# A change to a kernel

A Trainium2 kernel in raw Bass. Each change is traced through the code before it is run; then its result is given, and at the end why.

## The inputs

From the reference program:

~~~python
kernel_name = 'mk_xattn_seq_d2_seqx_r4_f9a3ee'
~~~

The reference program's inputs, by name, type and shape:

~~~text
x: float32 [128, 128, 256]
ctx_1024: float32 [128, 128, 256]
mask_1x1xSxS2_fk1: float32 [1, 1, 128, 128]
mask_Bx1x1xS2_fk0: float32 [128, 1, 1, 128]
L0_xattn_mask: float32 [256, 256]
L0_xattn_wq: float32 [128, 16, 3]
L0_xattn_wk: float32 [128, 16, 3]
L0_xattn_wv: float32 [128, 16, 3]
L0_xattn_gamma: float32 [128]
L0_xattn_beta: float32 [128]
L1_xattn_mha1_wq: float32 [256, 256]
L1_xattn_mha1_bq: float32 [256]
L1_xattn_mha1_wk: float32 [256, 256]
L1_xattn_mha1_bk: float32 [256]
L1_xattn_mha1_wv: float32 [256, 256]
L1_xattn_mha1_bv: float32 [256]
L1_xattn_mha1_wo: float32 [256, 256]
L1_xattn_mha1_bo: float32 [256]
L1_xattn_mha2_wq: float32 [256, 256]
L1_xattn_mha2_bq: float32 [256]
L1_xattn_mha2_wk: float32 [256, 256]
L1_xattn_mha2_bk: float32 [256]
L1_xattn_mha2_wv: float32 [256, 256]
L1_xattn_mha2_bv: float32 [256]
L1_xattn_mha2_wo: float32 [256, 256]
L1_xattn_mha2_bo: float32 [256]
L1_xattn_ffn_w1: float32 [256, 1024]
L1_xattn_ffn_b1: float32 [1024]
L1_xattn_ffn_w2: float32 [1024, 256]
L1_xattn_ffn_b2: float32 [256]
L1_xattn_ln1_g: float32 [256]
L1_xattn_ln1_b: float32 [256]
L1_xattn_ln2_g: float32 [256]
L1_xattn_ln2_b: float32 [256]
L1_xattn_ln3_g: float32 [256]
L1_xattn_ln3_b: float32 [256]
~~~

## The kernel

This version passes the check below. Parts that the changes do not touch are left out, as marked.

~~~python
from contextlib import ExitStack
import concourse.bass as bass
from concourse import mybir
F32 = mybir.dt.float32
BF16 = mybir.dt.bfloat16
ALU = mybir.AluOpType
ACT = mybir.ActivationFunctionType
P = 128
D = 16
TILES = 4
TOK = TILES * P
CHUNKS = 16
HI, MID, LO = range(3)
SLOTS = [(HI, HI), (HI, MID), (HI, LO), (MID, HI), (MID, MID), (LO, HI)]
STACK = len(SLOTS) * D
STACKED = STACK + 3
# ... lines 17 to 23 stand in the diff
        self.u = 2 * k + par
    def plus(self, n):
        at = self.par + n
        return Unit(self.k + at // 2, at % 2)
    def number(self):
        return self.u if isinstance(self.u, int) else None
def wait_sp(sp, sem, value, passed):
    if isinstance(value, int):
        wait(sp, sem, value)
    else:
        wait_apart(sp, sem, value, passed)
def wait(eng, sem, value):
    if isinstance(value, int) and value <= 0:
        return
    eng.wait_ge(sem, value)
def wait_apart(eng, sem, value, passed):
    eng.wait_ge(sem, value).then_inc(passed, 1)
def iterations(eng, n, before, after, body):
    assert n % 2 == 0
    first = 1
    last = max(n // 2 - (before + 1) // 2, first)
    for t in range(-before, 2 * first):
        body(Unit(t // 2, t % 2))
    if last > first:
        with eng.Fori(first, last) as k:
            body(Unit(k, 0))
# ... lines 50 to 55 stand in the diff
def reset(nc, sems):
    with nc.Block() as block:
        @block.gpsimd
        def _(pool):
            for s in sems:
                pool.sem_clear(s)
def constants(nc, top, l0, io, c):
    def sb(name, shape, dt=F32):
        c[name] = top.enter_context(nc.sbuf_tensor(name, shape, dt))
        return c[name]
# ... lines 66 to 68 left out
    L = io["x"].shape[2]
    LT = L // P
    NB = io["x"].shape[0]
    F = io["ffn_w1"].shape[1]
    ident = sb("ident", [P, P])
    identb = sb("identb", [P, P], BF16)
# ... lines 75 to 86 left out
    conv = {n: sb_l0(f"conv_{n}", [P, 3, P]) for n in "qkv"}
# ... lines 88 to 92 left out
    with ExitStack() as ctx:
        dense = {n: ctx.enter_context(nc.sbuf_tensor(f"dense_{n}", [P, 3, P], F32)) for n in "qk"}
        pad = ctx.enter_context(nc.sbuf_tensor("pad_rows", [P, P], F32))
        wo = {m: ctx.enter_context(nc.sbuf_tensor(f"setup_wo_{m}", [P, 2, L], F32)) for m in ("mha1", "mha2")}
# ... lines 97 to 103 left out
        turned = top.enter_context(nc.semaphore("masks_turned"))
# ... lines 105 to 179 left out
def attention(nc, top, c, io, phase):
    conv = phase == 0
    name = ("l0", "mha1", "mha2")[phase]
    H = 8 if conv else 16
    QUADS = H // 4
    KT = 2 if conv else 1
    BU = TILES // KT
# ... lines 187 to 200 stand in the diff
        sems = []
        def sem(n):
            sems.append(ctx.enter_context(nc.semaphore(f"{name}_{n}")))
            return sems[-1]
        if conv:
            x_pad = sb("x_pad", [P, 2, BU, L + 2])
            c_pad = sb("c_pad", [P, 2, BU, L + 2])
        else:
            xin = sb("xin", [P, 2, 2, TOK])
        if phase == 2:
            craw = sb("craw", [P, 2, TILES, L])
            cin = sb("cin", [P, 2, 2, TOK])
            pmask = sb("pmask", [P, 2, TILES, P])
        if not conv:
            wq, wk, wv, wo = (sb(n, [P, 2, L]) for n in ("wq", "wk", "wv", "wo"))
# ... lines 216 to 228 stand in the diff
        merged = sb("merged", [P, H * D])
        merged_t = sb("merged_t", [P, 2, P])
# ... lines 231 to 236 left out
        bank = [ctx.enter_context(nc.psum_tensor(f"{name}_bank{i}", [P, 512], F32)) for i in range(8)]
        work, sbank, tbank, pvbank, fbank = bank[0:2], bank[2:4], bank[4:6], bank[6], bank[7]
        const_ready, ones_ready = sem("const_ready"), sem("ones_ready")
        passed = {e: sem(f"passed_{e}") for e in ("pe", "act", "dve", "pool", "sp")}
        weights = sem("weights")
        xin_ld = [sem(f"xin_ld{i}") for i in range(2)]
        resid_ld = [sem(f"resid_ld{i}") for i in range(2)]
        pmask_ld = [sem(f"pmask_ld{i}") for i in range(2)]
# ... lines 245 to 259 stand in the diff
        turn_mm, recip_done, merged_done = sem("turn_mm"), sem("recip_done"), sem("merged_done")
        mt_mm, mt_out = sem("mt_mm"), sem("mt_out")
        out_mm = sem("out_mm")
# ... lines 263 to 269 stand in the diff
            c_units = io["ctx"].rearrange("(u b) c l -> u c b l", b=BU)
            out_rows = io["x1"].rearrange("(u b) s d -> u s b d", b=BU)
            out_cols = io["x1t"].rearrange("(u b) k p s -> u p (b k) s", b=BU)
# ... lines 273 to 275 left out
        else:
            src_t, src, dst, dst_t = (("x1t", "x1", "o1", "o1t"), ("o1t", "o1", "o2", "o2t"))[phase - 1]
# ... lines 278 to 280 left out
            out_rows = io[dst].rearrange("(u b) s d -> u s b d", b=BU)
            out_cols = io[dst_t].rearrange("(u b) k p s -> u p k b s", b=BU)
            bo = c[f"{name}_bo"]
# ... lines 284 to 313 stand in the diff
        block = running.enter_context(nc.Block())
        @block.sync
        def _(sp):
            if not conv:
# ... lines 318 to 325 stand in the diff
                else:
                    for kt in range(2):
                        sp.dma_start(xin[:, u.par, kt, :].rearrange("p (b s) -> p b s", b=BU),
                                     xt_units[u.u][:, kt]).then_inc(xin_ld[u.par], 16)
# ... lines 330 to 335 left out
            def load_resid(u):
                if conv:
                    wait_sp(sp, turn_mm, TILES * (u.u - 1), passed["sp"])
                else:
                    wait_sp(sp, z_done, TILES * (u.u - 1), passed["sp"])
                sp.dma_start(resid[:, u.par, :].rearrange("p (b d) -> p b d", b=BU),
# ... lines 342 to 359 stand in the diff
                else:
                    for kt in range(2):
                        sp.dma_start(out_cols[u.u][:, kt],
# ... lines 363 to 379 left out
        @block.tensor
        def _(pe):
# ... lines 382 to 492 stand in the diff
                mm.then_inc(att_pv, 1)
# ... lines 494 to 500 stand in the diff
                    mm = nc.tensor.transpose(fbank[:, q * P:(q + 1) * P], heads_out[:, j % 2, q * P:(q + 1) * P],
                                             c["ident"][:, :])
                if conv:
                    mm = nc.tensor.transpose(fbank[:, 2 * P:3 * P], resid[:, u.par, j * P:(j + 1) * P], c["ident"][:, :])
                mm.then_inc(turn_mm, 1)
            def turn_merged(u, j):
                pe.wait_ge(merged_done, TILES * u.u + j + 1)
                for a in range(2):
                    mm = nc.tensor.transpose(fbank[:, a * P:(a + 1) * P], merged[:, a * P:(a + 1) * P], c["ident"][:, :])
                mm.then_inc(mt_mm, 1)
            def output_step(u, j):
                pe.wait_ge(mt_out, TILES * u.u + j + 1)
# ... lines 513 to 550 stand in the diff
                        pv_step(t, i)
# ... lines 552 to 589 stand in the diff
                    wait_apart(act, att_mm, CHUNKS * u.u + i + 1, passed["act"])
                else:
                    act.wait_ge(att_masked, CHUNKS * u.u + i + 1)
                if phase == 2:
                    b = TILES * u.u + ATT[i][0]
                    ins = nc.scalar.activation(probs[:, i % 4, :], tbank[i % 2][:, :], ACT.Exp,
                                               bias=c["pad_bias"][:, bass.ds(b, 1)])
                else:
                    ins = nc.scalar.activation(probs[:, i % 4, :], tbank[i % 2][:, :], ACT.Exp)
                ins.then_inc(att_exp, 1)
# ... lines 600 to 638 stand in the diff
        @block.vector
        def _(dve):
            nc.vector.memset(vals[:, :, :, :, D:32], 0.0).then_inc(max_step, 1)
            dve.wait_ge(max_step, 1)
            nc.vector.memset(vals[:, :, :, :, D:D + 1], 1.0).then_inc(const_ready, 1)
# ... lines 644 to 647 left out
            def max_of(u, i):
                j, h0 = SCO[i]
                if phase == 2 and i == 0:
                    dve.wait_ge(pmask_ready, u.u + 1)
                wait(dve, score_max, CHUNKS * u.u + i - 1)
                wait_apart(dve, score_mm, CHUNKS * u.u + i + 1, passed["dve"])
# ... lines 654 to 676 stand in the diff
                if conv:
                    l0 = (j % 2) * P
                    mask = c["mask0t"][:, kt, l0:l0 + P]
                else:
                    mask = c["mask1t"][:, :]
                bank_ = tbank[i % 2][:, :].rearrange("p (s l) -> p s l", s=4)
                nc.vector.tensor_tensor(bank_, bank_, mask.unsqueeze(1).to_broadcast([P, 4, P]), ALU.add
                                        ).then_inc(att_masked, 1)
            def merge(u, j):
                n = TILES * u.u + j
                heads = fbank[:, 0:QUADS * P].rearrange("p (h e) -> p h e", e=32)
                dve.wait_ge(turn_mm, n + 1)
                nc.vector.reciprocal(recips[:, :].unsqueeze(2), heads[:, :, D:D + 1]).then_inc(recip_done, 1)
                dve.wait_ge(recip_done, n + 1)
                nc.vector.tensor_tensor(merged[:, :].rearrange("p (h d) -> p h d", d=D), heads[:, :, 0:D],
                                        recips[:, :].unsqueeze(2).to_broadcast([P, H, D]), ALU.mult
                                        ).then_inc(merged_done, 1)
# ... lines 694 to 700 stand in the diff
                    ins = nc.vector.tensor_tensor(z[:, r, :], fbank[:, 2 * P:3 * P], merged[:, :], ALU.add)
# ... lines 702 to 713 left out
            def normalise(u, j):
                n = TILES * u.u + j
                r = j % 2
                dve.wait_ge(rstd_done, n + 1)
                nc.vector.tensor_scalar(z[:, r, :], z[:, r, :], moments[:, r, 0:1], rstd[:, r, 0:1],
# ... lines 719 to 743 stand in the diff
            def pad_edges(u):
                wait_apart(pool, xin_ld[u.par], 16 * XIN_LOADS * (u.k + 1), passed["pool"])
                for buf in (x_pad, c_pad):
                    ins = nc.gpsimd.tensor_copy(buf[:, u.par, :, 0:L + 2:L + 1], buf[:, u.par, :, 2:L:L - 3])
                ins.then_inc(padded, 1)
# ... lines 749 to 753 left out
            def scale_pmask(u):
                wait_apart(pool, pmask_ld[u.par], 16 * (u.k + 1), passed["pool"])
                m = pmask[:, u.par, :, :]
# ... lines 757 to 763 stand in the diff
                n = HALVES * u.u + i
                rest = yproj[:, i % 2, :]
                pool.wait_ge(mid_done, n + 1)
                nc.gpsimd.tensor_tensor(parts[:, u.par, i, LO, :], rest, parts[:, u.par, i, MID, :], ALU.subtract
                                        ).then_inc(split_done, 1)
            def power(u, j):
                n = TILES * u.u + j
                r = j % 2
                pool.wait_ge(var_done, n + 1)
                nc.gpsimd.tensor_tensor(rstd[:, r, :], moments[:, r, 1:2], c["minus_half"][:, :], ALU.pow
                                        ).then_inc(rstd_done, 1)
            def affine(u, j):
# ... lines 776 to 780 left out
                nc.gpsimd.tensor_tensor(row, z[:, j % 2, :], ln_g[:, 0:W], ALU.mult).then_inc(scaled, 1)
                pool.wait_ge(scaled, n + 1)
                nc.gpsimd.tensor_tensor(row, row, ln_b[:, 0:W], ALU.add).then_inc(y_done, 1)
            def body(t):
# ... lines 785 to 804 stand in the diff
        reset(nc, sems)
def feed_forward(nc, top, c, io):
    NB, _, L = io["x"].shape
    F = io["ffn_w1"].shape[1]
    FT = F // P
    N = NB // TILES
    EPS = 1e-6
    with ExitStack() as ctx:
        def sb(n, shape, dt=F32):
            return ctx.enter_context(nc.sbuf_tensor(f"ffn_{n}", shape, dt))
        def sem(n):
            return ctx.enter_context(nc.semaphore(f"ffn_{n}"))
        w1, w2 = sb("w1", [P, 2, F]), sb("w2", [P, FT, L])
        xin = sb("xin", [P, 2, 2, TOK])
# ... lines 819 to 823 left out
        hbank = [ctx.enter_context(nc.psum_tensor(f"ffn_h{i}", [P, 512], F32)) for i in range(4)]
        obank = [ctx.enter_context(nc.psum_tensor(f"ffn_o{i}", [P, 512], F32)) for i in range(4)]
        weights = sem("weights")
        xin_ld = [sem(f"xin_ld{i}") for i in range(2)]
# ... lines 828 to 831 left out
        z_done, stats_done, moments_done, var_done, rstd_done = (
            sem("z_done"), sem("stats_done"), sem("moments_done"), sem("var_done"), sem("rstd_done"))
        normed, scaled, y_done = sem("normed"), sem("scaled"), sem("y_done")
        passed, passed_sp = sem("passed_dve"), sem("passed_sp")
# ... lines 836 to 971 left out
    NB, S, L = arrays["in_x"].shape
# ... lines 973 to 979 left out
~~~

## The check

Each version is built for the chip and then run in the instruction-level simulator with its race detector on. The run must end, and the outputs must be finite and agree with the reference within bounds. A version can fail by a data race, a semaphore race, a deadlock, NaN or inf, wrong values, a read of memory that it has not written, or a refusal by the build. The simulator fills memory that was never written with NaN and refuses most reads of bytes that still belong to an earlier tile. The race detector takes semaphore waits and drains, with what follows from them, as order. Queue order serves between TensorE's matmuls and transposes, except in the row-tile case below; on another engine it does not order a compute instruction's write after an earlier compute instruction's read, whatever the distance. It also counts as data races, when nothing orders them, two engines on one PSUM bank and 32-partition quadrant, reads included; two matmuls from different row tiles of one tiling mode into one bank and quadrant; and two Pool instructions in which different Q7 cores both read or both write the same 16 partitions, the cores being counted from each operand's start partition. A wait on an engine's compute instruction covers its earlier compute instructions. Most reads of SBUF or PSUM bytes last written under another tensor's name are refused, padding included.

## Change 1, to the kernel above

~~~diff
--- before.py
+++ after.py
@@ -17,7 +17,23 @@
 MASKED = -1.0e9
 LOWEST = -3.0e38
 PV_LAG = 2
-F_AT = (7, 8, 9, 11, 8, 10)
+FINISH = ({"turn": 6, "merge": 7, "norm": 7, "normalise": 9},
+          {"turn": 6, "merge": 7, "turn_merged": 7, "output": 8, "norm": 9, "normalise": 11})
+SCORE_SLOTS = ([5 + i * 13 // 15 for i in range(CHUNKS)], [6 + i * 12 // 15 for i in range(CHUNKS)],
+               [6 + i * 12 // 15 for i in range(CHUNKS)])
+WORK = (
+    [((0,), "values", 1, 0), ((1,), "values", 1, 1), ((2,), "turn_y", -1, 2), ((4,), "max", 0, 1),
+     ((6,), "turn_y", -1, 3), ((7, 8), "project", 2, 0), ((9, 10), "project", 2, 1), ((10,), "turn_y", 0, 0),
+     ((13,), "max", 1, 0), ((14,), "turn_y", 0, 1)],
+    [((0,), "values", 1, 0), ((2,), "values", 1, 1), ((4,), "turn_y", -1, 2), ((4,), "max", 0, 1),
+     ((5,), "project", 2, 0), ((7,), "project", 2, 1), ((8,), "turn_y", -1, 3),
+     ((9,), "project", 2, 2), ((11,), "project", 2, 3), ((12,), "turn_y", 0, 0), ((14,), "max", 1, 0),
+     ((15,), "turn_y", 0, 1)],
+    [((0,), "values", 1, 0), ((2,), "values", 1, 1), ((3,), "context", 2, 0), ((4,), "turn_y", -1, 2),
+     ((4,), "max", 0, 1), ((5,), "project", 2, 0), ((6,), "context", 2, 1), ((7,), "project", 2, 1),
+     ((8,), "turn_y", -1, 3), ((9,), "project", 2, 2), ((11,), "project", 2, 3), ((12,), "turn_y", 0, 0),
+     ((14,), "max", 1, 0), ((15,), "turn_y", 0, 1)],
+)
 class Unit:
     def __init__(self, k, par):
         self.k, self.par = k, par
@@ -50,6 +66,24 @@
             body(Unit(k, 1))
     for t in range(2 * last, n + after):
         body(Unit(t // 2, t % 2))
+class WorkBanks:
+    def __init__(self, uses, n):
+        self.uses, self.n = uses, n
+        self.at = {(what, step): (i, off) for i, (_, what, off, step) in enumerate(uses)}
+        assert len(uses) % 2 == 0
+    def bank(self, what, step):
+        return self.at[what, step][0] % 2
+    def before(self, t, place):
+        if t.number() is None:
+            return len(self.uses) * t.u + place + self.before(Unit(1, 0), 0) - 2 * len(self.uses)
+        return sum(0 <= i + off < self.n for i in range(-3, t.u + 1)
+                   for p, (_, _, off, _) in enumerate(self.uses) if i < t.u or p < place)
+    def number(self, u, what, step):
+        place, off = self.at[what, step]
+        return self.before(u.plus(-off), place)
+    def in_slot(self, t, slot):
+        return [(t.plus(off), what, step, slots.index(slot), len(slots))
+                for slots, what, off, step in self.uses if slot in slots and exists(t.plus(off), self.n)]
 def exists(unit, n):
     at = unit.number()
     return at is None or 0 <= at < n
@@ -187,14 +221,13 @@
     N = io["x"].shape[0] // BU
     GROUPS = H // 8
     HALVES = 2 * GROUPS
-    VSTEPS = 1 if conv else 2
+    VSTEPS = 2
     W = P if conv else 2 * P
     SCALE = 8.0 ** -0.5 if conv else float(D) ** -0.5
     EPS = 1e-5 if conv else 1e-6
     L = io["x"].shape[2]
     KEYS = KT * P
     SH = 512 // KEYS
-    TT = P // 1
     with ExitStack() as ctx:
         def sb(n, shape, dt=F32):
             return ctx.enter_context(nc.sbuf_tensor(f"{name}_{n}", shape, dt))
@@ -216,13 +249,13 @@
         resid = sb("resid", [P, 2, TILES * W])
         yproj = sb("yproj", [P, 2, TOK])
         parts = sb("parts", [P, 2, HALVES, 3, TOK], BF16)
-        stack = sb("stack", [P, 2, 2, H, TOK], BF16)
+        stack = sb("stack", [P, 2, 2 * H, TOK], BF16)
         vals = sb("vals", [P, 2, TILES, H, 32])
         junk = sb("junk", [P, 2, 512], BF16)
         maxes = sb("maxes", [P, TILES, H])
         max_rest = sb("max_rest", [P, TILES, H])
         max_parts = sb("max_parts", [P, TILES, 3, H], BF16)
-        max_rows = sb("max_rows", [3 * H, TOK], BF16)
+        max_rows = sb("max_rows", [3 * H, 2 * P], BF16)
         probs = sb("probs", [P, 4, 512])
         heads_out = sb("heads_out", [P, 2, QUADS * P])
         recips = sb("recips", [P, H])
@@ -245,15 +278,12 @@
         padded = sem("padded")
         pmask_ready = sem("pmask_ready")
         resid_ready = sem("resid_ready")
-        ctx_mm, ctx_out = sem("ctx_mm"), sem("ctx_out")
-        proj_mm, proj_out = sem("proj_mm"), sem("proj_out")
+        work_mm, work_out = sem("work_mm"), sem("work_out")
         mid_done = sem("mid_done")
         rest_step, split_done = sem("rest_step"), sem("split_done")
-        val_mm, val_out = sem("val_mm"), sem("val_out")
-        stack_in = [[sem(f"stack_in{p}{g}") for g in range(GROUPS)] for p in range(2)]
+        stack_in = [sem(f"stack_in{p}") for p in range(2)]
         score_mm, score_max = sem("score_mm"), sem("score_max")
         max_step, max_split = sem("max_step"), sem("max_split")
-        max_mm, max_out = sem("max_mm"), sem("max_out")
         max_in = [sem(f"max_in{i}") for i in range(2)]
         att_mm, att_masked, att_exp, att_pv = sem("att_mm"), sem("att_masked"), sem("att_exp"), sem("att_pv")
         heads_done = sem("heads_done")
@@ -263,7 +293,6 @@
         z_done, stats_done, moments_done, var_done, rstd_done = (
             sem("z_done"), sem("stats_done"), sem("moments_done"), sem("var_done"), sem("rstd_done"))
         normed, scaled, y_done = sem("normed"), sem("scaled"), sem("y_done")
-        yt_mm, yt_out = sem("yt_mm"), sem("yt_out")
         stored = [sem(f"stored{i}") for i in range(2)]
         if conv:
             x_units = io["x"].rearrange("(u b) c l -> u c b l", b=BU)
@@ -284,30 +313,41 @@
             ln_g, ln_b, ln_gc, ln_bc = (c[f"ln{phase}_{n}"] for n in ("g", "b", "gc", "bc"))
         mask2_units = io["mask2"].rearrange("(u b) i j m -> u (b i j m)", b=TILES) if phase == 2 else None
         XIN_LOADS = 2 if conv else (2 if phase == 1 else 3)
-        HALF_SIDE = [(g, side) for g in range(GROUPS) for side in range(2)]
+        HALF_SIDE = [(g, side) for side in range(2) for g in range(GROUPS)]
+        FILLS = [(s, pair[0], (0, 1)) for s, pair in enumerate(SLOTS) if conv and pair[0] == pair[1]]
+        FILLS += [(s, pair[side], (side,)) for s, pair in enumerate(SLOTS) for side in range(2)
+                  if not (conv and pair[0] == pair[1])]
+        def place(side, h):
+            return 2 * h + side if conv else H * side + 2 * (h % 8) + h // 8
+        def side_of(sides):
+            if len(sides) == 2:
+                return slice(0, 2 * H)
+            return slice(sides[0], 2 * H, 2) if conv else slice(H * sides[0], H * sides[0] + H)
         def att_chunks():
             return [(j, q, kt) for j in range(TILES) for q in range(QUADS) for kt in range(KT)]
-        def score_chunks():
-            return [(j, h) for g in range(GROUPS) for j in range(TILES) for h in range(8 * g, 8 * g + 8, SH)]
-        ATT, SCO = att_chunks(), score_chunks()
+        ATT = att_chunks()
+        SCO = [(j, h) for j in range(TILES) for h in range(0, H, SH)]
         assert len(ATT) == len(SCO) == CHUNKS
-        SCORE_SLOT = [5 + i // 2 for i in range(CHUNKS)]
-        MAX_SLOT = 14
-        NORM_STEP = 4 if conv else 5
-        V_SLOT = range(VSTEPS)
-        C_SLOT = [2, 3]
-        P_SLOT = [4, 5, 7, 9] if not conv else [2, 4]
-        def finish_at(slot, step):
-            for off in (0, -1):
-                for j in range(TILES):
-                    if 4 * j + F_AT[step] == slot - 16 * off:
-                        return off, j
-            return None
-        def all_finish(n, t, slot, step):
-            at = finish_at(slot, step)
-            if at and exists(t.plus(at[0]), n):
-                return t.plus(at[0]), at[1]
-            return None
+        SCORE_SLOT, finish = SCORE_SLOTS[phase], FINISH[not conv]
+        banks = WorkBanks(WORK[phase], N)
+        P_SLOT = [slots[-1] for slots, what, _, _ in WORK[phase] if what == "project"]
+        def scores_in(t, slot):
+            return [(t.plus(off), i) for off in (0, 1) for i in range(CHUNKS)
+                    if SCORE_SLOT[i] == slot + 16 * (1 - off) and exists(t.plus(off), N)]
+        def splits_in(t, slot):
+            return [(t.plus(off), half) for off in (0, 1) for half in range(2)
+                    if SCORE_SLOT[8 * half + 7] + 1 == slot + 16 * (1 - off) and exists(t.plus(off), N)]
+        def finish_in(t, slot, step):
+            return [(t.plus(off), j) for off in (0, -1) for j in range(TILES)
+                    if 4 * j + finish[step] == slot - 16 * off and exists(t.plus(off), N)]
+        PV_RING = 4 // QUADS
+        def pv_col(j):
+            return (j % PV_RING) * QUADS * P
+        def work_count(u, what, step):
+            return banks.number(u, what, step) + 1
+        def turned(u, j, back=0):
+            v, i = u.plus((j - back) // TILES), (j - back) % TILES
+            return work_count(v, "turn_y", i) if exists(v, N) else 0
         def projected(u, i):
             return HALVES * u.u + i + 1
         running = ExitStack()
@@ -318,8 +358,8 @@
                 for t, n in ((wq, "wq"), (wk, "wk"), (wv, "wv"), (wo, "wo")):
                     sp.dma_start(t[:, :, :], io[f"{name}_{n}"].rearrange("(k p) n -> p k n", p=P)).then_inc(weights, 16)
             def load(u):
-                wait_sp(sp, proj_mm, projected(u.plus(-2), HALVES - 1), passed["sp"])
-                wait_sp(sp, val_mm, VSTEPS * (u.u - 1), passed["sp"])
+                if exists(u.plus(-2), N):
+                    wait_sp(sp, work_mm, work_count(u.plus(-2), "values", VSTEPS - 1), passed["sp"])
                 if conv:
                     sp.dma_start(x_pad[:, u.par, :, 1:L + 1], x_units[u.u]).then_inc(xin_ld[u.par], 16)
                     sp.dma_start(c_pad[:, u.par, :, 1:L + 1], c_units[u.u]).then_inc(xin_ld[u.par], 16)
@@ -342,18 +382,18 @@
                              res_units[u.u]).then_inc(resid_ld[u.par], 16)
             def fill_stack(u):
                 wait_sp(sp, att_mm, CHUNKS * (u.u - 1), passed["sp"])
-                for i, (g, side) in enumerate(HALF_SIDE):
-                    wait_sp(sp, split_done, projected(u, i), passed["sp"])
-                    for s, pair in enumerate(SLOTS):
-                        sp.dma_start(stack[s * D:(s + 1) * D, u.par, side, 8 * g:8 * g + 8, :],
-                                     parts[:, u.par, i, pair[side], :]).then_inc(stack_in[u.par][g], 16)
+                wait_sp(sp, split_done, projected(u, HALVES - 1), passed["sp"])
+                for s, part, sides in FILLS:
+                    sp.dma_start(stack[s * D:(s + 1) * D, u.par, side_of(sides), :],
+                                 parts[:, u.par, GROUPS * sides[0]:GROUPS * (sides[-1] + 1), part, :]
+                                 ).then_inc(stack_in[u.par], 16)
             def store(u):
                 wait_sp(sp, y_done, TILES * (u.u + 1), passed["sp"])
                 if conv:
                     sp.dma_start(out_cols[u.u], y[:, u.par, :, :]).then_inc(stored[u.par], 16)
                 else:
                     sp.dma_start(out_rows[u.u], y[:, u.par, :, :]).then_inc(stored[u.par], 16)
-                wait_sp(sp, yt_out, TILES * (u.u + 1), passed["sp"])
+                wait_sp(sp, work_out, turned(u, TILES - 1), passed["sp"])
                 if conv:
                     sp.dma_start(out_rows[u.u], y_t[:, u.par, :].rearrange("p (b d) -> p b d", b=BU)
                                  ).then_inc(stored[u.par], 16)
@@ -382,111 +422,91 @@
             if not conv:
                 pe.wait_ge(weights, 16 * 4)
             pe.wait_ge(const_ready, 1)
-            def context_step(u, i):
+            def context_step(u, i, bank_):
                 if i == 0:
                     pe.wait_ge(xin_ld[u.par], 16 * XIN_LOADS * (u.k + 1))
-                wait(pe, val_out, VSTEPS * (u.u - 1) + i + 1 if not isinstance(u.u, int) or u.u >= 1 else 0)
                 for j in range(TILES):
-                    mm = nc.tensor.transpose(work[i][:, j * P:(j + 1) * P], craw[:, u.par, j, i * P:(i + 1) * P],
+                    mm = nc.tensor.transpose(bank_[:, j * P:(j + 1) * P], craw[:, u.par, j, i * P:(i + 1) * P],
                                              c["ident"][:, :])
-                mm.then_inc(ctx_mm, 1)
-            def project_step(u, i):
+                mm.then_inc(work_mm, 1)
+            def project_step(u, i, bank_, piece, pieces):
                 g, side = HALF_SIDE[i]
-                if i == 0:
+                if piece == 0:
+                    if i == 0 and conv:
+                        pe.wait_ge(padded, u.u + 1)
+                    elif i == 0 and phase == 1:
+                        pe.wait_ge(xin_ld[u.par], 16 * XIN_LOADS * (u.k + 1))
+                    elif side == 1 and g == 0 and phase == 2:
+                        pe.wait_ge(work_out, work_count(u, "context", 1))
+                taps = 3 if conv else 2
+                for tap in range(taps * piece // pieces, taps * (piece + 1) // pieces):
                     if conv:
-                        pe.wait_ge(padded, u.u + 1)
-                    elif phase == 1:
-                        pe.wait_ge(xin_ld[u.par], 16 * XIN_LOADS * (u.k + 1))
-                if i >= 2:
-                    pe.wait_ge(proj_out, projected(u, i - 2))
-                elif phase == 2:
-                    pe.wait_ge(ctx_out, 2 * u.u + i + 1)
-                    if i == 0:
-                        pe.wait_ge(ctx_out, 2 * u.u + 2)
-                elif phase == 1:
-                    wait(pe, val_out, VSTEPS * (u.u - 1) + i + 1 if u.number() != 0 else 0)
-                elif i == 0:
-                    wait(pe, val_out, u.u)
-                else:
-                    wait(pe, max_out, u.u - 1)
-                if conv:
-                    src = (x_pad, c_pad)[side]
-                    for tap in range(3):
-                        mm = nc.tensor.matmul(work[i % 2][:, :].rearrange("p (b l) -> p b l", b=BU),
-                                              c["conv"]["qk"[side]][:, tap, :], src[:, u.par, :, tap:tap + L],
-                                              start=(tap == 0), stop=(tap == 2))
-                else:
-                    w = (wq, wk)[side]
-                    src = cin if phase == 2 and side == 1 else xin
-                    for kt in range(2):
-                        mm = nc.tensor.matmul(work[i % 2][:, :], w[:, kt, g * P:(g + 1) * P], src[:, u.par, kt, :],
-                                              start=(kt == 0), stop=(kt == 1))
-                mm.then_inc(proj_mm, 1)
-            def value_step(u, i):
-                if conv:
-                    pe.wait_ge(proj_out, projected(u, 0))
-                    for j in range(TILES):
+                        mm = nc.tensor.matmul(bank_[:, :].rearrange("p (b l) -> p b l", b=BU),
+                                              c["conv"]["qk"[side]][:, tap, :],
+                                              (x_pad, c_pad)[side][:, u.par, :, tap:tap + L],
+                                              start=(tap == 0), stop=(tap == taps - 1))
+                    else:
+                        src = cin if phase == 2 and side == 1 else xin
+                        mm = nc.tensor.matmul(bank_[:, :], (wq, wk)[side][:, tap, g * P:(g + 1) * P],
+                                              src[:, u.par, tap, :], start=(tap == 0), stop=(tap == taps - 1))
+                if piece == pieces - 1:
+                    mm.then_inc(work_mm, 1)
+            def value_step(u, i, bank_):
+                for j in range(2):
+                    if conv:
                         for tap in range(3):
-                            at = (j % 2) * P + tap
-                            mm = nc.tensor.matmul(work[0][:, j * P:(j + 1) * P], c_pad[:, u.par, j // 2, at:at + P],
+                            at = j * P + tap
+                            mm = nc.tensor.matmul(bank_[:, j * P:(j + 1) * P], c_pad[:, u.par, i, at:at + P],
                                                   c["conv"]["v"][:, tap, :], start=(tap == 0), stop=(tap == 2))
-                else:
-                    pe.wait_ge(proj_out, projected(u, 2 + i))
-                    if i == 1:
-                        wait(pe, max_out, u.u)
-                    src = cin if phase == 2 else xin
-                    for j in range(2):
-                        tile = 2 * i + j
+                    else:
+                        at = (2 * i + j) * P
                         for kt in range(2):
-                            mm = nc.tensor.matmul(work[i][:, j * L:(j + 1) * L], src[:, u.par, kt, tile * P:(tile + 1) * P],
+                            mm = nc.tensor.matmul(bank_[:, j * L:(j + 1) * L],
+                                                  (cin if phase == 2 else xin)[:, u.par, kt, at:at + P],
                                                   wv[:, kt, :], start=(kt == 0), stop=(kt == 1))
-                mm.then_inc(val_mm, 1)
+                mm.then_inc(work_mm, 1)
             def score_step(u, i):
                 j, h0 = SCO[i]
-                if j == 0 and h0 % 8 == 0:
-                    g = h0 // 8
-                    pe.wait_ge(stack_in[u.par][g], 16 * 2 * len(SLOTS) * (u.k + 1))
+                if i == 0:
+                    pe.wait_ge(stack_in[u.par], 16 * len(FILLS) * (u.k + 1))
                 wait(pe, score_max, CHUNKS * u.u + i - 1)
                 first = (j // KT) * KT * P
                 for s in range(SH):
+                    h = h0 + s
                     mm = nc.tensor.matmul(sbank[i % 2][:, s * KEYS:(s + 1) * KEYS],
-                                          stack[0:STACK, u.par, 0, h0 + s, j * P:(j + 1) * P],
-                                          stack[0:STACK, u.par, 1, h0 + s, first:first + KEYS], start=True, stop=True)
+                                          stack[0:STACK, u.par, place(0, h), j * P:(j + 1) * P],
+                                          stack[0:STACK, u.par, place(1, h), first:first + KEYS], start=True, stop=True)
                 mm.then_inc(score_mm, 1)
-            def max_turn(u):
-                if exists(u.plus(1), N):
-                    pe.wait_ge(proj_out, projected(u.plus(1), HALVES - 1))
-                elif not conv:
-                    pe.wait_ge(val_out, VSTEPS * (u.u + 1))
-                else:
-                    wait(pe, max_out, u.u)
-                wait_apart(pe, max_split, u.u + 1, passed["pe"])
-                for j in range(TILES):
-                    mm = nc.tensor.transpose(work[1][0:3 * H, j * 64:(j + 1) * 64].bitcast(BF16),
-                                             max_parts[:, j, :, :].rearrange("p a h -> p (a h)"), c["identb"][:, :])
-                mm.then_inc(max_mm, 1)
+            def max_turn(u, half, bank_):
+                wait_apart(pe, max_split, 2 * u.u + half + 1, passed["pe"])
+                for j in range(2):
+                    mm = nc.tensor.transpose(bank_[0:3 * H, j * 64:(j + 1) * 64].bitcast(BF16),
+                                             max_parts[:, 2 * half + j, :, :].rearrange("p a h -> p (a h)"),
+                                             c["identb"][:, :])
+                mm.then_inc(work_mm, 1)
             def attend_step(u, i):
                 j, q, kt = ATT[i]
-                if i == 0:
-                    pe.wait_ge(max_in[u.par], 16 * (u.k + 1))
-                    if u.number() == 0:
+                if i % 8 == 0:
+                    pe.wait_ge(max_in[i // 8], 16 * (u.u + 1))
+                    if u.number() == 0 and i == 0:
                         pe.wait_ge(ones_ready, 2)
                 wait(pe, att_exp, CHUNKS * u.u + i - 1)
                 key = ((j // KT) * KT + kt) * P
                 for s in range(4):
                     h = 4 * q + s
-                    mm = nc.tensor.matmul(tbank[i % 2][:, s * P:(s + 1) * P], stack[0:STACKED, u.par, 1, h, key:key + P],
-                                          stack[0:STACKED, u.par, 0, h, j * P:(j + 1) * P], start=True, stop=True)
+                    mm = nc.tensor.matmul(tbank[i % 2][:, s * P:(s + 1) * P],
+                                          stack[0:STACKED, u.par, place(1, h), key:key + P],
+                                          stack[0:STACKED, u.par, place(0, h), j * P:(j + 1) * P], start=True, stop=True)
                 mm.then_inc(att_mm, 1)
             def pv_step(u, i):
                 j, q, kt = ATT[i]
                 if i == 0:
-                    pe.wait_ge(val_out, VSTEPS * (u.u + 1))
+                    pe.wait_ge(work_out, work_count(u, "values", VSTEPS - 1))
                 if i % 4 == 0:
-                    wait(pe, heads_done, TILES * u.u + j)
+                    wait(pe, heads_done, TILES * u.u + j + 1 - PV_RING)
                 pe.wait_ge(att_exp, CHUNKS * u.u + i + 1)
                 for s in range(4):
-                    mm = nc.tensor.matmul(pvbank[32 * s:32 * s + 32, q * P:(q + 1) * P],
+                    mm = nc.tensor.matmul(pvbank[32 * s:32 * s + 32, pv_col(j) + q * P:pv_col(j) + (q + 1) * P],
                                           vals[:, u.par, (j // KT) * KT + kt, 4 * q + s, :],
                                           probs[:, i % 4, s * P:(s + 1) * P], start=(kt == 0), stop=(kt == KT - 1),
                                           tile_position=(0, 32 * s))
@@ -494,7 +514,7 @@
             def turn_heads(u, j):
                 n = TILES * u.u + j
                 pe.wait_ge(heads_done, n + 1)
-                wait(pe, yt_out, n)
+                wait(pe, z_done, n)
                 if conv and j == 0:
                     pe.wait_ge(resid_ld[u.par], 16 * (u.k + 1))
                 for q in range(QUADS):
@@ -513,38 +533,40 @@
                 for a in range(2):
                     mm = nc.tensor.matmul(fbank[:, 0:L], merged_t[:, a, :], wo[:, a, :], start=(a == 0), stop=(a == 1))
                 mm.then_inc(out_mm, 1)
-            def turn_y(u, j):
+            def turn_y(u, j, bank_):
                 pe.wait_ge(normed, TILES * u.u + j + 1)
                 for a in range(W // P):
-                    mm = nc.tensor.transpose(fbank[:, a * P:(a + 1) * P], z[:, j % 2, a * P:(a + 1) * P],
+                    mm = nc.tensor.transpose(bank_[:, a * P:(a + 1) * P], z[:, j % 2, a * P:(a + 1) * P],
                                              c["ident"][:, :])
-                mm.then_inc(yt_mm, 1)
+                mm.then_inc(work_mm, 1)
             def body(t):
                 for slot in range(16):
-                    if slot in V_SLOT and exists(t.plus(1), N):
-                        value_step(t.plus(1), V_SLOT.index(slot))
-                    if phase == 2 and slot in C_SLOT and exists(t.plus(2), N):
-                        context_step(t.plus(2), C_SLOT.index(slot))
-                    if slot in P_SLOT and exists(t.plus(2), N):
-                        project_step(t.plus(2), P_SLOT.index(slot))
-                    if exists(t.plus(1), N):
-                        for i in range(CHUNKS):
-                            if SCORE_SLOT[i] == slot:
-                                score_step(t.plus(1), i)
-                        if slot == MAX_SLOT:
-                            max_turn(t.plus(1))
                     if exists(t, N):
                         attend_step(t, slot)
                         if slot >= PV_LAG:
                             pv_step(t, slot - PV_LAG)
-                    if at := all_finish(N, t, slot, 3):
-                        turn_y(*at)
+                    for u, i in scores_in(t, slot):
+                        score_step(u, i)
+                    for u, what, step, piece, pieces in banks.in_slot(t, slot):
+                        bank_ = work[banks.bank(what, step)]
+                        if piece == 0:
+                            wait(pe, work_out, banks.number(u, what, step) - 1)
+                        if what == "project":
+                            project_step(u, step, bank_, piece, pieces)
+                        elif what == "values":
+                            value_step(u, step, bank_)
+                        elif what == "context":
+                            context_step(u, step, bank_)
+                        elif what == "max":
+                            max_turn(u, step, bank_)
+                        else:
+                            turn_y(u, step, bank_)
                     if not conv:
-                        if at := all_finish(N, t, slot, 2):
+                        for at in finish_in(t, slot, "output"):
                             output_step(*at)
-                        if at := all_finish(N, t, slot, 1):
+                        for at in finish_in(t, slot, "turn_merged"):
                             turn_merged(*at)
-                    if at := all_finish(N, t, slot, 0):
+                    for at in finish_in(t, slot, "turn"):
                         turn_heads(*at)
                 if exists(t, N):
                     for i in range(CHUNKS - PV_LAG, CHUNKS):
@@ -552,38 +574,34 @@
             iterations(pe, N, 2, 1, body)
         @block.scalar
         def _(act):
-            def context_out(u, i):
-                act.wait_ge(ctx_mm, 2 * u.u + i + 1)
-                nc.scalar.activation(cin[:, u.par, i, :], work[i][:, :], ACT.Copy).then_inc(ctx_out, 1)
-            def project_out(u, i):
+            def context_out(u, i, bank_):
+                nc.scalar.activation(cin[:, u.par, i, :], bank_[:, :], ACT.Copy).then_inc(work_out, 1)
+            def project_out(u, i, bank_):
                 g, side = HALF_SIDE[i]
-                act.wait_ge(proj_mm, projected(u, i))
                 wait(act, split_done, projected(u, i) - 2)
                 if i == 0:
-                    for gg in range(GROUPS):
-                        wait(act, stack_in[u.par][gg], 16 * 2 * len(SLOTS) * u.k)
+                    wait(act, stack_in[u.par], 16 * len(FILLS) * u.k)
                 args = {"scale": SCALE if side == 0 else 1.0}
                 if not conv:
                     args["bias"] = ((c["bq"], c["bk"])[side])[name][:, g:g + 1]
                 for out in (yproj[:, i % 2, :], parts[:, u.par, i, HI, :]):
-                    last = nc.scalar.activation(out, work[i % 2][:, :], ACT.Identity, **args)
-                last.then_inc(proj_out, 1)
-            def value_out(u, i):
-                act.wait_ge(val_mm, VSTEPS * u.u + i + 1)
+                    last = nc.scalar.activation(out, bank_[:, :], ACT.Identity, **args)
+                last.then_inc(work_out, 1)
+            def value_out(u, i, bank_):
                 if i == 0:
                     wait(act, att_pv, CHUNKS * (u.u - 1))
-                n = TILES // VSTEPS
-                nc.scalar.activation(vals[:, u.par, i * n:(i + 1) * n, :, 0:D],
-                                     work[i][:, :].rearrange("p (j h d) -> p j h d", j=n, d=D), ACT.Copy
-                                     ).then_inc(val_out, 1)
-            def max_rows_out(u):
-                act.wait_ge(max_mm, u.u + 1)
-                if u.number() != 0:
-                    p = u.plus(-1)
-                    act.wait_ge(max_in[p.par], 16 * (p.k + 1))
-                nc.scalar.activation(max_rows[:, :], work[1][0:3 * H, 0:256].bitcast(BF16), ACT.Copy).then_inc(max_out, 1)
-                act.wait_ge(max_out, u.u + 1)
-                act.dma_start(stack[STACK:STACKED, u.par, 0, :, :], max_rows[:, :]).then_inc(max_in[u.par], 16)
+                nc.scalar.activation(vals[:, u.par, 2 * i:2 * i + 2, :, 0:D],
+                                     bank_[:, 0:2 * H * D].rearrange("p (j h d) -> p j h d", j=2, d=D), ACT.Copy
+                                     ).then_inc(work_out, 1)
+            def max_rows_out(u, half, bank_):
+                if half == 1:
+                    act.wait_ge(max_in[0], 16 * (u.u + 1))
+                else:
+                    wait(act, max_in[1], 16 * u.u)
+                nc.scalar.activation(max_rows[:, :], bank_[0:3 * H, 0:P].bitcast(BF16), ACT.Copy).then_inc(work_out, 1)
+                act.wait_ge(work_out, work_count(u, "max", half))
+                act.dma_start(stack[STACK:STACKED, u.par, side_of((0,)), 2 * half * P:2 * (half + 1) * P], max_rows[:, :]
+                              ).then_inc(max_in[half], 16)
             def exp_step(u, i):
                 wait(act, att_pv, CHUNKS * u.u + i - 3)
                 if phase == 2:
@@ -600,39 +618,35 @@
             def heads_copy(u, j):
                 act.wait_ge(att_pv, CHUNKS * u.u + 4 * j + 4)
                 wait(act, turn_mm, TILES * u.u + j - 1)
-                nc.scalar.activation(heads_out[:, j % 2, :], pvbank[:, 0:QUADS * P], ACT.Copy).then_inc(heads_done, 1)
+                nc.scalar.activation(heads_out[:, j % 2, :], pvbank[:, pv_col(j):pv_col(j) + QUADS * P], ACT.Copy
+                                     ).then_inc(heads_done, 1)
             def merged_out(u, j):
                 act.wait_ge(mt_mm, TILES * u.u + j + 1)
                 nc.scalar.activation(merged_t[:, :, :], fbank[:, 0:2 * P].rearrange("p (a s) -> p a s", a=2), ACT.Copy
                                      ).then_inc(mt_out, 1)
-            def y_out(u, j):
-                act.wait_ge(yt_mm, TILES * u.u + j + 1)
+            def y_out(u, j, bank_):
                 if j == 0:
                     wait(act, stored[u.par], 16 * (2 if conv else 3) * u.k)
                 for a in range(W // P):
                     last = nc.scalar.activation(y_t[:, u.par, a * TOK + j * P:a * TOK + (j + 1) * P],
-                                                fbank[:, a * P:(a + 1) * P], ACT.Identity,
+                                                bank_[:, a * P:(a + 1) * P], ACT.Identity,
                                                 scale=ln_gc[:, a:a + 1], bias=ln_bc[:, a:a + 1])
-                last.then_inc(yt_out, 1)
+                last.then_inc(work_out, 1)
             def body(t):
                 for slot in range(16):
-                    if slot in V_SLOT and exists(t.plus(1), N):
-                        value_out(t.plus(1), V_SLOT.index(slot))
-                    if phase == 2 and slot in C_SLOT and exists(t.plus(2), N):
-                        context_out(t.plus(2), C_SLOT.index(slot))
-                    if slot in P_SLOT and exists(t.plus(2), N):
-                        project_out(t.plus(2), P_SLOT.index(slot))
-                    if slot == MAX_SLOT and exists(t.plus(1), N):
-                        max_rows_out(t.plus(1))
                     if exists(t, N):
-                        exp_step(t, slot)
                         if slot >= PV_LAG + 3 and (slot - PV_LAG - 3) % 4 == 0:
                             heads_copy(t, (slot - PV_LAG - 3) // 4)
-                    if at := all_finish(N, t, slot, 3):
-                        y_out(*at)
+                        exp_step(t, slot)
                     if not conv:
-                        if at := all_finish(N, t, slot, 1):
+                        for at in finish_in(t, slot, "turn_merged"):
                             merged_out(*at)
+                    for u, what, step, piece, pieces in banks.in_slot(t, slot):
+                        if piece == pieces - 1:
+                            bank_ = work[banks.bank(what, step)]
+                            act.wait_ge(work_mm, work_count(u, what, step))
+                            {"project": project_out, "values": value_out, "context": context_out,
+                             "max": max_rows_out, "turn_y": y_out}[what](u, step, bank_)
                 if exists(t, N):
                     heads_copy(t, TILES - 1)
             iterations(act, N, 2, 1, body)
@@ -654,23 +668,27 @@
                 mask = c["mask0"][:, j % 2, :] if conv else (c["mask1"][:, :] if phase == 1 else pmask[:, u.par, j, :])
                 for s in range(SH):
                     cols = slice(s * KEYS, (s + 1) * KEYS)
+                    h = h0 + s
+                    col = (h % 8) * GROUPS + h // 8
                     ins = nc.vector.tensor_tensor_reduce(
                         out=junk[:, i % 2, cols], in0=sbank[i % 2][:, cols], in1=mask, scale=1.0, scalar=LOWEST,
-                        op0=ALU.add, op1=ALU.max, accum_out=maxes[:, j, h0 + s:h0 + s + 1])
+                        op0=ALU.add, op1=ALU.max, accum_out=maxes[:, j, col:col + 1])
                 ins.then_inc(score_max, 1)
-            def split_max(u):
-                dve.wait_ge(score_max, CHUNKS * (u.u + 1))
-                wait(dve, max_mm, u.u)
-                nc.vector.tensor_scalar(max_parts[:, :, HI, :], maxes[:, :, :], -1.0, None, ALU.mult).then_inc(max_step, 1)
-                dve.wait_ge(max_step, 3 * u.u + 2)
-                nc.vector.scalar_tensor_tensor(out=max_rest[:, :, :], in0=maxes[:, :, :], scalar=-1.0,
-                                               in1=max_parts[:, :, HI, :], op0=ALU.mult, op1=ALU.subtract
+            def split_max(u, half):
+                steps = 3 * (2 * u.u + half) + 1
+                m, rest = maxes[:, 2 * half:2 * half + 2, :], max_rest[:, 2 * half:2 * half + 2, :]
+                hi, mid, lo = (max_parts[:, 2 * half:2 * half + 2, part, :] for part in range(3))
+                dve.wait_ge(score_max, CHUNKS * u.u + 8 * half + 8)
+                if exists(u.plus(-1), N):
+                    dve.wait_ge(work_mm, work_count(u.plus(-1), "max", half))
+                nc.vector.tensor_scalar(hi, m, -1.0, None, ALU.mult).then_inc(max_step, 1)
+                dve.wait_ge(max_step, steps + 1)
+                nc.vector.scalar_tensor_tensor(out=rest, in0=m, scalar=-1.0, in1=hi, op0=ALU.mult, op1=ALU.subtract
                                                ).then_inc(max_step, 1)
-                dve.wait_ge(max_step, 3 * u.u + 3)
-                nc.vector.tensor_copy(max_parts[:, :, MID, :], max_rest[:, :, :]).then_inc(max_step, 1)
-                dve.wait_ge(max_step, 3 * u.u + 4)
-                nc.vector.tensor_tensor(max_parts[:, :, LO, :], max_rest[:, :, :], max_parts[:, :, MID, :], ALU.subtract
-                                        ).then_inc(max_split, 1)
+                dve.wait_ge(max_step, steps + 2)
+                nc.vector.tensor_copy(mid, rest).then_inc(max_step, 1)
+                dve.wait_ge(max_step, steps + 3)
+                nc.vector.tensor_tensor(lo, rest, mid, ALU.subtract).then_inc(max_split, 1)
             def mask_scores(u, i):
                 j, q, kt = ATT[i]
                 dve.wait_ge(att_mm, CHUNKS * u.u + i + 1)
@@ -694,7 +712,7 @@
             def norm(u, j):
                 n = TILES * u.u + j
                 r = j % 2
-                wait(dve, yt_mm, n - 1)
+                wait(dve, work_mm, turned(u, j, 2))
                 wait(dve, scaled, n - 1)
                 if conv:
                     dve.wait_ge(merged_done, n + 1)
@@ -719,25 +737,20 @@
                                         ALU.subtract, ALU.mult).then_inc(normed, 1)
             def body(t):
                 for slot in range(16):
-                    if exists(t.plus(1), N):
-                        for i in range(CHUNKS):
-                            if SCORE_SLOT[i] == slot:
-                                max_of(t.plus(1), i)
-                        if slot == MAX_SLOT - 1:
-                            split_max(t.plus(1))
                     if exists(t, N) and phase != 2:
                         mask_scores(t, slot)
+                    for at in splits_in(t, slot):
+                        split_max(*at)
+                    for at in finish_in(t, slot, "merge"):
+                        merge(*at)
+                    for at in finish_in(t, slot, "norm"):
+                        norm(*at)
+                    for at in finish_in(t, slot, "normalise"):
+                        normalise(*at)
+                    for u, i in scores_in(t, slot):
+                        max_of(u, i)
                     if slot - 1 in P_SLOT and exists(t.plus(2), N):
                         mid_part(t.plus(2), P_SLOT.index(slot - 1))
-                    if not conv:
-                        if at := all_finish(N, t, slot, 2):
-                            norm(*at)
-                    if at := all_finish(N, t, slot, NORM_STEP):
-                        normalise(*at)
-                    if at := all_finish(N, t, slot, 0):
-                        merge(*at)
-                        if conv:
-                            norm(*at)
             iterations(dve, N, 2, 1, body)
         @block.gpsimd
         def _(pool):
@@ -757,7 +770,7 @@
                 nc.gpsimd.tensor_scalar(m, m, MASKED, None, ALU.mult).then_inc(pmask_ready, 1)
             def first_rest(u, i):
                 n = HALVES * u.u + i
-                pool.wait_ge(proj_out, n + 1)
+                pool.wait_ge(work_out, work_count(u, "project", i))
                 rest = yproj[:, i % 2, :]
                 nc.gpsimd.tensor_tensor(rest, rest, parts[:, u.par, i, HI, :], ALU.subtract).then_inc(rest_step, 1)
             def low_part(u, i):
@@ -785,20 +798,20 @@
                 if not conv and exists(t, N):
                     add_bias(t)
                 for slot in range(16):
+                    for at in finish_in(t, slot, "norm"):
+                        power(*at)
                     if slot in P_SLOT and exists(t.plus(2), N):
                         first_rest(t.plus(2), P_SLOT.index(slot))
                     if slot - 1 in P_SLOT and exists(t.plus(2), N):
                         low_part(t.plus(2), P_SLOT.index(slot - 1))
-                    if at := all_finish(N, t, slot, 0 if conv else 2):
-                        power(*at)
-                    if at := all_finish(N, t, slot, NORM_STEP):
+                    for at in finish_in(t, slot, "normalise"):
                         affine(*at)
                     if slot == 15 and phase == 2 and exists(t.plus(2), N):
                         scale_pmask(t.plus(2))
                     if slot == 15 and conv and exists(t.plus(3), N):
                         pad_edges(t.plus(3))
             for p in range(2):
-                nc.gpsimd.memset(stack[STACK:STACKED, p, 1, :, :], 1.0).then_inc(ones_ready, 1)
+                nc.gpsimd.memset(stack[STACK:STACKED, p, side_of((1,)), :], 1.0).then_inc(ones_ready, 1)
                 pool.wait_ge(ones_ready, p + 1)
             iterations(pool, N, 3, 1, body)
         running.close()
~~~

### Trace

1. The hunks, in diff order.
 - Tables `FINISH`, `SCORE_SLOTS`, `WORK`: new slots. `WORK` lists every use of the two PSUM banks `work[0]`, `work[1]`.
 - `WorkBanks`: bank by place in the list, number by counting existing uses.
 - `VSTEPS` is 2 in every phase; `TT` goes.
 - `stack` merges side and head into one dimension of 2H; `max_rows` halves to 2*P columns.
 - Semaphores `ctx_*`, `proj_*`, `val_*`, `max_mm`/`max_out`, `yt_*` merge into `work_mm`, `work_out`; `stack_in` becomes one per parity.
 - `HALF_SIDE` order, `FILLS`, `place`, `side_of`, `SCO`, slot helpers, `pv_col`, `turned`.
 - SP: `load`, `fill_stack`, `store` waits.
 - PE: all work steps take `bank_`; `pvbank` becomes a ring; `turn_y` moves from `fbank` to `work`.
 - ACT: matching evacuations, `max_rows` by halves.
 - DVE: `split_max` by halves, `maxes` columns permuted, body reordered.
 - Pool: `first_rest` waits on `work_out`; ones memset goes through `side_of((1,))`.

2. Tables and helper counts. Phase 0 has 10 uses, phase 1 has 12, phase 2 has 14, so `assert len(uses) % 2 == 0` holds. For H=8 in conv, `SCO` has 4*4 = 16 entries with SH=2; for H=16, SH=4 and again 16. `ATT` is 4*2*2 = 16 or 4*4*1 = 16. The assertion closes.

3. `FILLS` shapes. In conv, the equal pairs (HI,HI) and (MID,MID) copy `parts[:, 0:2, part, :]`, 128*2*TOK elements, into 16 rows * 16 places * TOK: equal. Does element order agree with `place`? The source walks partition, then side; the destination walks row d, then place 2*h+side. With partition = 8*d+h this matches. For H=16 the source walks partition, then group, and `place` gives H*side + 2*(h%8) + h//8, the same order. The `maxes` column `(h % 8) * GROUPS + h // 8` agrees with it. The projection's column layout is in lines left out, but the old eight-head copy relied on the same division. The count `16 * len(FILLS) * (k+1)` equals the issued increments per unit of one parity.

4. `max_rows` by halves. Half 0 writes after `wait(act, max_in[1], 16 * u.u)`, which is the previous unit's half-1 DMA. Half 1 waits `max_in[0] >= 16*(u+1)`, its own unit's half-0 DMA. The single buffer is protected. The DMA waits on `work_out` at the copy's own count, so the copy has completed. The shape 3H x 256 into 3 x H x 256 matches. Closed.

5. `pvbank` ring. In conv QUADS=2, so PV_RING=2 and columns are 0 or 256; otherwise the ring is 1. `wait(pe, heads_done, TILES*u + j + 1 - PV_RING)` covers reuse of the same columns. With the ring of 2, can PE write tile j+1's columns while ACT copies tile j from the same bank? In conv, tile 1's first `pv_step` waits for `heads_done` of 4u+0, which does not cover tile 0's copy (that copy makes it 4u+1). So `pvbank` sees a TensorE write at columns 256 and up while `heads_copy` may read columns 0 to 255, in the same bank and quadrants. The remaining wait of that `pv_step` is `att_exp >= CHUNKS*u + 5`. ACT copies heads of tile 0 at slot 5 before `exp_step(t, 5)`, while chunk 4's exponent is issued at slot 4, before the copy. So `att_exp >= 5` does not cover the copy either. `attend_step(6)`, however, precedes `pv_step(4)` in PE order at slot 6, and it waits `att_exp >= CHUNKS*u + 5`, again chunk 4. No printed wait in the PE queue places the copy before the write. This is a suspected bank conflict in the Trainium skill's PSUM sense: any two engines on one bank and 32-partition quadrant collide, whatever the columns.

6. Work banks. `bank` returns `self.at[what, step][0] % 2`, the place in the list. PE waits `wait(pe, work_out, banks.number(u, what, step) - 1)`. With number n, this leaves exactly use n-1 possibly still being read. By itself it is safe only if uses n-1 and n lie in different banks. In the steady loop all uses exist, the list length is even, and places alternate, so it holds there. The question is what happens at the edges, where `before` counts only existing uses but `bank` still uses list place.

7. Phase 0, places: 0 values0, 1 values1, 2 turn_y, 3 max, 4 turn_y, 5 project0, 6 project1, 7 turn_y, 8 max, 9 turn_y. At t=-2 only offset 2 exists: project0 (bank 1, number 0) and project1 (bank 0, number 1). At t=-1, slot 0, values0 of unit 0 is next: place 0, bank 0. `before(Unit(-1), 0)` sums i=-3 (none), i=-2 (two projects), i=-1 with p<0 (none), so number = 2. The wait is `work_out >= 1`.

8. What does `work_out >= 1` cover? ACT's first increment is on the last activation of project0. Project1's two activations read `work[0]` and make it 2. So `value_step(0, 0, work[0])` may write bank 0 while ACT still reads project1 from it.

9. Does anything else order them? `value_step` has no wait in conv. At t=-1 slot 0 `attend_step` is skipped since `exists(t, N)` is false for -1; `scores_in` has off=0 giving unit -1 (absent), and off=1 needs SCORE_SLOT 0 (the lowest is 5). At t=-2 slots 11 to 15 PE issues nothing. The earlier waits are `const_ready` and `padded >= 1`, neither of which follows project1's evacuation. Nothing orders the pair.

10. The fault repeats: values1 (bank 1, number 3), then project0 of unit 1 (bank 1, number 4) waits only `work_out >= 3`, leaving values1 unread. In phase 1 places 5 and 7 (project1, project2) are both bank 1 and consecutive at t=-2; project2 waits only for `work_out >= 1`. The last trip of phase 0 has turn_y at places 7 and 9, both bank 1.

11. Does a hang come first? At t=-2 the chain needs the loads, `padded`, two projections and their evacuations; `split_done - 2` is not positive for unit 0, and `stack_in` at k=0 waits for zero. All proceed, so the colliding matmul is reached.

12. The remaining places. `split_max` half 0 runs after eight maxima and reuses `max_parts` after the earlier unit's `work_mm` for that half. `norm` waits `turned(u, j, 2)`, two tiles back, matching `z[:, j % 2]`. `turn_heads` waits `z_done >= n`, guarding `fbank` from the previous tile's reader. Nothing found there precedes step 7.

13. Weighing: the first fault met is in phase 0's prologue, a TensorE write to `work[0]` unordered with ACT's read of project1. It stands on every schedule because no wait exists. The `pvbank` pair of step 5 would come later. The forecast is a data race on a PSUM bank.

Verdict before the run: it fails with a data race (chance of passing: 4 in 100).

### Result

The version failed with a data race.

~~~text
PsumBankConflict: PSUM bank conflict (core 0): Activation READ(l0_bank0) and the earlier PE WRITE(l0_bank0) both use PSUM bank 0, partitions 0-31, and nothing orders them: the earlier instruction is PE instruction #18 and engine Activation is only synchronized with PE instructions through #16.
Prior Instruction I-445 :  PE Matmult out=[dt.float32@l0_bank0_set:[[512, 128], [1, 128]]] in=[dt.float32@conv_v_set+128:[[384, 128], [1, 128]], dt.float32@l0_c_pad_set+1:[[1032, 128], [1, 128]]] start_tensor_calc=False stop_tensor_calc=False tile_size=(128, 128) tile_position=(0, 0) 
Current Instruction I-2339 : ACT Activation wait:S[l0_work_mm]>=2 out=[dt.float32@l0_yproj_set+512:[[1024, 128], [1, 512]]] in=[dt.float32@l0_bank0_set:[[512, 128], [1, 512]], 0, 1, 0] func=ActivationFunctionType.Identity 
~~~

## Trying a fix

Steps 6 to 9 found it. PE #18 is the Matmult of `value_step(0, 0)` into `l0_bank0`; the ACT Identity waiting for `l0_work_mm` >= 2 evacuates project1. `number - 1` asks only for `work_out` >= 1. Waits need the full number when the previous existing use shares the bank. Step 5's `pvbank` pair is mended too.

~~~diff
--- before.py
+++ after.py
@@ -82,4 +82,14 @@
         place, off = self.at[what, step]
         return self.before(u.plus(-off), place)
+    def free(self, u, what, step):
+        place, off = self.at[what, step]
+        t = u.plus(-off)
+        number = self.before(t, place)
+        if t.number() is None:
+            return number - 1
+        earlier = [p for i in range(-3, t.u + 1) for p, (_, _, o, _) in enumerate(self.uses)
+                   if 0 <= i + o < self.n and (i < t.u or p < place)]
+        clash = bool(earlier) and earlier[-1] % 2 == place % 2
+        return number if clash else number - 1
     def in_slot(self, t, slot):
         return [(t.plus(off), what, step, slots.index(slot), len(slots))
@@ -504,5 +514,5 @@
                     pe.wait_ge(work_out, work_count(u, "values", VSTEPS - 1))
                 if i % 4 == 0:
-                    wait(pe, heads_done, TILES * u.u + j + 1 - PV_RING)
+                    wait(pe, heads_done, TILES * u.u + j)
                 pe.wait_ge(att_exp, CHUNKS * u.u + i + 1)
                 for s in range(4):
@@ -551,5 +561,5 @@
                         bank_ = work[banks.bank(what, step)]
                         if piece == 0:
-                            wait(pe, work_out, banks.number(u, what, step) - 1)
+                            wait(pe, work_out, banks.free(u, what, step))
                         if what == "project":
                             project_step(u, step, bank_, piece, pieces)
~~~

At the edges two consecutive uses of one bank now have the evacuation between them; in the loop the places alternate, so one outstanding evacuation stays allowed. The `pvbank` wait puts each tile's copy before the next tile's matmuls. Both new waits look back to work that ACT issues without needing later PE work, so a deadlock looks unlikely. The risk is a further fault, hidden so far, in the later phases or in lines left out. Chance of passing: 77 in 100.

The patched version passed the check.

The check confirms the three hunks together, not on a chip; no run tested the `pvbank` hunk alone. The work-bank fault is cured: `free` waits for `number` only where the previous existing use shares the bank, and elsewhere as before. The stricter `heads_done` wait gives up conv's overlap of tile j+1's matmuls with tile j's copy, which one bank does not permit. `PV_RING` and `pv_col` remain but no longer buy overlap, so they could go.

## Why change 1 failed

The rule is the check's own and the Trainium skill's PSUM page's: engines on one bank and 32-partition quadrant need order, even at disjoint columns, so it covers `pvbank` too. Before the change each kind of use had its own semaphore; conv's values waited for `proj_out`. `pvbank` had one set of columns, guarded by `TILES * u.u + j`. A chip can be harmed too: that page reports colliding reads returning wrong data, and the matmul can overwrite project1 before it is read.

The trace in hindsight. Steps 7 to 9 decided the case and hold. One detail of step 10 is false: "The last trip of phase 0 has turn_y at places 7 and 9, both bank 1". With `after` = 1 the last trip is t=N, whose uses are places 2 and 4, bank 0; places 7 and 9 are consecutive in trip N-1, where the max between them is absent.

Step 5's second fault follows from the printed waits, but no run showed it. The patched version closes it with `TILES * u.u + j`, 4u+1 for tile 1.

Step 3 leaned on left-out lines for the projection's column layout.

To carry over. When a change shares PSUM banks through one use counter, work out bank and wait value on the first and last trips, where absent uses break the alternation. For a ring inside one bank, check the reader of the other columns as well.
